# Earlier placement of the routing steps and first-expert token mixing, with the first-expert key-weight splits spread out, inside the receptance phase of a raw Bass MoE token-shift kernel

A Trainium2 kernel in raw Bass, reviewed for correctness before it was run.

## The reference

~~~python
import numpy as np
import jax
import jax.numpy as jnp
def _softmax(x, axis=-1):
    return jax.nn.softmax(x, axis=axis)
def _gelu(x):
    return jax.nn.gelu(x, approximate=True)
def _silu(x):
    return jax.nn.silu(x)
def _sigmoid(x):
    return jax.nn.sigmoid(x)
def _layernorm(x, axis=-1, eps=1e-05):
    m = jnp.mean(x, axis=axis, keepdims=True)
    v = jnp.var(x, axis=axis, keepdims=True)
    return (x - m) / jnp.sqrt(v + eps)
def _scatter_add(tgt, idx, src, axis=0):
    return tgt.at[idx].add(src)
def _segment_sum(src, seg, n):
    return jax.ops.segment_sum(src, seg, n)
kernel_name = 'mk_cond_resid_d1_seqx_r2_3a38c0'
def setup_inputs(seed: int=0):
    np.random.seed(seed)
    _w = jnp.asarray
    def _rec_inputs():
        import jax
        import jax.numpy as jnp
        _rk = jax.random.key(seed)
        x = -0.0003929 + 0.9999 * jax.random.normal(jax.random.fold_in(_rk, 1), (8, 1024, 512), jnp.float32)
        _lenS = 1024 - jax.random.randint(jax.random.fold_in(_rk, 7), (8,), 0, max(1, 1024 // 4) + 1, jnp.int32)
        _lenS2 = 1024 - jax.random.randint(jax.random.fold_in(_rk, 8), (8,), 0, max(1, 1024 // 4) + 1, jnp.int32)
        itok_BxS_2_50255 = jax.random.randint(jax.random.fold_in(_rk, 11), (8, 1024), 2, 25128, jnp.int32)
        cond_1024 = -0.00920427 + 1.00102 * jax.random.normal(jax.random.fold_in(_rk, 12), (8, 512), jnp.float32)
        return (x, itok_BxS_2_50255, cond_1024)
    x, itok_BxS_2_50255, cond_1024 = _rec_inputs()
    def _L0_cond_setup():
        import jax, jax.numpy as jnp
        import numpy as np
        HASH_PRIME = 5099
        MIN_CAPACITY = 4
        key = jax.random.key(seed)
        ks = jax.random.split(key, 8)
        B, T, D, F, E = (8, 1024, 512, 1024, 16)
        return {'x': jax.random.normal(ks[0], (B, T, D), dtype=jnp.float32), 'token_ids': jax.random.randint(ks[1], (B, T), 0, 50257, dtype=jnp.int32), 'shift_state': jax.random.normal(ks[2], (B, D), dtype=jnp.float32), 'time_maa_k': jax.random.uniform(ks[3], (D,), dtype=jnp.float32), 'time_maa_r': jax.random.uniform(ks[4], (D,), dtype=jnp.float32), 'w_recept': jax.random.normal(ks[5], (D, D), dtype=jnp.float32) * 0.02, 'w_key': jax.random.normal(ks[6], (E, D, F), dtype=jnp.float32) * 0.02, 'w_value': jax.random.normal(ks[7], (E, F, D), dtype=jnp.float32) * 0.02}
    _L0_cond_all = _L0_cond_setup()
    _L0_cond_in = {k: v for k, v in _L0_cond_all.items() if k in ('time_maa_k', 'time_maa_r', 'w_recept', 'w_key', 'w_value')}
    del _L0_cond_all
    return {'x': x, 'itok_BxS_2_50255': itok_BxS_2_50255, 'cond_1024': cond_1024, 'L0_cond_time_maa_k': _L0_cond_in['time_maa_k'], 'L0_cond_time_maa_r': _L0_cond_in['time_maa_r'], 'L0_cond_w_recept': _L0_cond_in['w_recept'], 'L0_cond_w_key': _L0_cond_in['w_key'], 'L0_cond_w_value': _L0_cond_in['w_value']}
def reference(x, itok_BxS_2_50255, cond_1024, L0_cond_time_maa_k, L0_cond_time_maa_r, L0_cond_w_recept, L0_cond_w_key, L0_cond_w_value):
    import jax
    import jax.numpy as jnp
    def _L0_cond_ref(x, token_ids, shift_state, time_maa_k, time_maa_r, w_recept, w_key, w_value):
        import jax, jax.numpy as jnp
        import numpy as np
        HASH_PRIME = 5099
        MIN_CAPACITY = 4
        B, T, D = x.shape
        E = w_key.shape[0]
        N = B * T
        C = max(MIN_CAPACITY, N // E)
        xprev = jnp.concatenate([shift_state[:, None, :], x[:, :-1]], axis=1)
        dxprev = xprev - x
        xk = x + dxprev * time_maa_k
        xr = x + dxprev * time_maa_r
        e_idx = token_ids.reshape(N).astype(jnp.int32) * HASH_PRIME % E
        onehot = (e_idx[:, None] == jnp.arange(E, dtype=jnp.int32)[None, :]).astype(jnp.int32)
        pos = jnp.take_along_axis(jnp.cumsum(onehot, axis=0), e_idx[:, None], axis=1)[:, 0] - 1
        keep = pos < C
        slot = jnp.where(keep, e_idx * C + pos, E * C)
        xk_flat = xk.reshape(N, D)
        buf = jnp.zeros((E * C + 1, D), dtype=x.dtype).at[slot].set(xk_flat)
        expert_in = buf[:E * C].reshape(E, C, D)
        h = jnp.square(jax.nn.relu(jnp.einsum('ecd,edf->ecf', expert_in, w_key)))
        expert_out = jnp.einsum('ecf,efd->ecd', h, w_value)
        out_pad = jnp.concatenate([expert_out.reshape(E * C, D), jnp.zeros((1, D), dtype=x.dtype)], axis=0)
        y = out_pad[slot].reshape(B, T, D)
        r = jax.nn.sigmoid(jnp.einsum('btd,ed->bte', xr, w_recept))
        return r * y
    x = x + _L0_cond_ref(x, itok_BxS_2_50255, cond_1024, L0_cond_time_maa_k, L0_cond_time_maa_r, L0_cond_w_recept, L0_cond_w_key, L0_cond_w_value)
    return x
_drawn_inputs = setup_inputs
def setup_inputs(seed=0):
    import zlib
    import numpy as np
    out = dict(_drawn_inputs(seed))
    spreads = {}
    factors = {'cond_1024': 8.0, 'L0_cond_time_maa_r': 8.0, 'L0_cond_w_recept': 6.101}
    for name, (base, spread) in spreads.items():
        noise = np.random.default_rng([zlib.crc32(name.encode()), seed]).standard_normal(out[name].shape)
        drawn = base * np.exp(spread * noise) if base else spread * noise
        out[name] = jnp.asarray(drawn.astype(out[name].dtype))
    for name, factor in factors.items():
        out[name] = (out[name] * factor).astype(out[name].dtype)
    return out
~~~

## The kernel before

This version passed the check below.

~~~python
import math
from contextlib import ExitStack
import concourse.bass as bass
from concourse import mybir
F32 = mybir.dt.float32
F32R = mybir.dt.float32r
BF16 = mybir.dt.bfloat16
I32 = mybir.dt.int32
ALU = mybir.AluOpType
ACT = mybir.ActivationFunctionType
AX_X = mybir.AxisListType.X
HASH_PRIME = 5099
P = 128
RAW_SLOTS = 3
H_SLOTS = 3
X_SLOTS = 3
BLOCK = 32
MIX_SLOTS = 5
def moe_token_shift(nc, x, pairs, xs_t, ids, maa_k, maa_r, w_recept_t, w_key, w_value, out, gates):
    B, T = ids.shape
    E, D, F = w_key.shape
    N = B * T
    C = N // E
    J = N // P
    ST = C // P
    A = N // P
    G = N // C
    Q = P // BLOCK
    DQ = D // Q
    SB = C // BLOCK
    GB = T // C
    KD, KF = D // P, F // P
    assert E & (E - 1) == 0 and E * C == N and T & (T - 1) == 0 and T % J == 0 and T % C == 0
    assert D == 512 and F == 2 * D and ST == KD == Q == 4 and KF == 8 and G == 16
    assert DQ == KD * BLOCK
    unhash = pow(HASH_PRIME, -1, E)
    CHUNK = F
    FPC = CHUNK // D
    NCH = KD + KF // FPC
    N_CONST = 8
    PE_COUNT, PE_DROP, PE_INVERT, PE_SPREAD = 15, 27, 48, 50
    DVE_ROUTE = (8, 10, 17, 19, 21, 23, 28, 30, 31, 33, 34, 36, 37, 39, 40, 42, 44, 49, 51)
    POOL_DIFF = [g * KD + k for g in range(1, 11) for k in (1, 3)]
    FIRST_XK = (60, 61, 62, 63)
    FIRST_KEY = (56, 57, 58, 59)
    with ExitStack() as ctx:
        def sb(name, shape, dt):
            return ctx.enter_context(nc.sbuf_tensor(name, shape, dt))
        def psum(name):
            return ctx.enter_context(nc.psum_tensor(name, [P, 512], F32))
        def sem(name):
            return ctx.enter_context(nc.semaphore(name))
        ident = sb("ident", [P, P], F32)
        maar = sb("maar", [P, KD], F32)
        maak = sb("maak", [P, KD], F32)
        sigmoid_table = sb("sigmoid_table", [P, 1], F32)
        mask = sb("mask", [P, A], F32)
        row_tok = sb("row_tok", [P, A], I32)
        row_pair = sb("row_pair", [P, E * SB], I32)
        raw = sb("raw", [P, RAW_SLOTS, CHUNK], F32)
        gate = sb("gate", [P, ST, D], F32)
        phase1_words = []
        with ExitStack() as phase1:
            def p1(name, shape, dt=F32):
                phase1_words.append(math.prod(shape[1:]))
                return phase1.enter_context(nc.sbuf_tensor(name, shape, dt))
            xT = p1("xT", [P, X_SLOTS, KD, 1 + C])
            wr_raw = p1("wr_raw", [P, KD, D])
            wr_hi = p1("wr_hi", [P, KD, D], F32R)
            wr_lo = p1("wr_lo", [P, KD, D], F32R)
            mix = p1("mix", [P, MIX_SLOTS, C])
            xr_hi = p1("xr_hi", [P, 2, KD, C], F32R)
            xr_lo = p1("xr_lo", [P, 2, KD, C], F32R)
        pair_odd = sb("pair_odd", [P, SB, 2 * DQ], F32)
        wv_hi = sb("wv_hi", [P, KF, D], F32R)
        wv_lo = sb("wv_lo", [P, KF, D], F32R)
        hid = sb("hid", [P, H_SLOTS, C], F32)
        h_hi = sb("h_hi", [P, KF, C], F32R)
        h_lo = sb("h_lo", [P, KF, C], F32R)
        sb("phase1_rest", [P, sum(phase1_words) - 4 * KF * C - H_SLOTS * C - SB * 2 * DQ], F32)
        with ExitStack() as routing:
            def rt(name, shape, dt=F32):
                return routing.enter_context(nc.sbuf_tensor(name, shape, dt))
            residue = rt("residue", [P, E], I32)
            residue_b = rt("residue_b", [P, E], BF16)
            segment = rt("segment", [P, E, J], BF16)
            onehot = rt("onehot", [P, E, J], BF16)
            cum = rt("cum", [P, E, J])
            prod = rt("prod", [P, E, J])
            tri = rt("tri", [P, P], BF16)
            ones = rt("ones", [P, P], BF16)
            totals = rt("totals", [P, E], BF16)
            drop_total = rt("drop_total", [P, 1], BF16)
            index_b = rt("index_b", [P, P, J], BF16)
            index_j = rt("index_j", [P, J], BF16)
            oh_b = rt("oh_b", [P, P, J], BF16)
            oh_a = rt("oh_a", [P, A, J], BF16)
            oh_aw = rt("oh_aw", [P, 2, A, J], BF16)
            b_b = rt("b_b", [P, J], BF16)
            a_b = rt("a_b", [P, J], BF16)
            wide = {name: rt(name, [P, J], dt) for name, dt in (
                ("id_i", I32), ("id_low", I32), ("id_low_b", BF16), ("e_i", I32), ("e_f", F32),
                ("slot_keep", F32), ("within", F32), ("keep", F32), ("drop", F32), ("drop_cum", F32),
                ("drop_rank", F32), ("slot_drop", F32), ("slot_diff", F32), ("slot_i", I32),
                ("b_i", I32), ("a_i", I32), ("ones_j", F32))}
            slot_base = rt("slot_base", [P, E])
            off = rt("off", [P, E])
            filled = rt("filled", [P, E])
            empty = rt("empty", [P, E])
            empty_incl = rt("empty_incl", [P, E])
            empty_excl = rt("empty_excl", [P, E])
            lane = rt("lane", [P, 1])
            slot_pos = rt("slot_pos", [P, ST])
            select = rt("select", [P, Q, Q, BLOCK])
            lane_i = rt("lane_i", [P, 1], I32)
            quarter_i = rt("quarter_i", [P, 1], I32)
            quarter = rt("quarter", [P, 1])
            tok_j = rt("tok_j", [P, A])
            tok_f = rt("tok_f", [P, A])
        id_i = wide["id_i"][:, :]
        wk_hi = sb("wk_hi", [P, KD, F], F32R)
        wk_lo = sb("wk_lo", [P, KD, F], F32R)
        xrow = sb("xrow", [P, ST, D], F32)
        pair_even = sb("pair_even", [P, SB, 2 * DQ], F32)
        prev_t = sb("prev_t", [P, 2, C], F32)
        cur_t = sb("cur_t", [P, 2, C], F32)
        xk_hi = sb("xk_hi", [P, KD, C], F32R)
        xk_lo = sb("xk_lo", [P, KD, C], F32R)
        pair = [pair_even, pair_odd]
        acc = [psum(f"acc{i}") for i in range(4)]
        rt_bank = psum("rt_bank")
        count_ps = rt_bank[:, 0:2 * E]
        drop_ps = rt_bank[:, 2 * E:2 * E + 1]
        inv_ps = rt_bank[:, P:P + 2 * A]
        tok_ps = rt_bank[:, 2 * P:2 * P + Q * A]
        s_ids = sem("s_ids")
        s_maar = sem("s_maar")
        s_maak = sem("s_maak")
        s_wrec = [sem(f"s_wrec{k}") for k in range(KD)]
        s_raw = [sem(f"s_raw{i}") for i in range(RAW_SLOTS)]
        s_x = [[sem(f"s_x{b}{k}") for k in range(KD)] for b in range(X_SLOTS)]
        s_store = [sem(f"s_store{t}") for t in range(ST)]
        s_cur = [sem(f"s_cur{t}") for t in range(ST)]
        s_pair = [sem(f"s_pair{b}") for b in range(2)]
        s_gat = [sem(f"s_gat{t}") for t in range(ST)]
        s_scat = [sem(f"s_scat{t}") for t in range(ST)]
        s_zero = sem("s_zero")
        s_ident = sem("s_ident")
        s_table = sem("s_table")
        s_const = sem("s_const")
        s_index = sem("s_index")
        s_route = sem("s_route")
        s_totals = sem("s_totals")
        s_drops = sem("s_drops")
        s_count = sem("s_count")
        s_oh = sem("s_oh")
        s_inv = sem("s_inv")
        s_tok = sem("s_tok")
        s_spread = sem("s_spread")
        s_rows = sem("s_rows")
        s_wrhi = sem("s_wrhi")
        s_wrlo = sem("s_wrlo")
        s_diff = sem("s_diff")
        s_pool_diff = sem("s_pool_diff")
        s_mix = sem("s_mix")
        s_rhi = sem("s_rhi")
        s_rlo = sem("s_rlo")
        s_R = sem("s_R")
        s_sig = sem("s_sig")
        s_whi = sem("s_whi")
        s_wlo = sem("s_wlo")
        s_block = sem("s_block")
        s_xdiff = sem("s_xdiff")
        s_xk = sem("s_xk")
        s_xhi = sem("s_xhi")
        s_xlo = sem("s_xlo")
        s_U = sem("s_U")
        s_relu = sem("s_relu")
        s_sq = sem("s_sq")
        s_hhi = sem("s_hhi")
        s_hlo = sem("s_hlo")
        s_D = sem("s_D")
        s_y = sem("s_y")
        s_res = sem("s_res")
        block = ctx.enter_context(nc.Block())
        @block.sync
        def _(sp):
            def load_group(g, k):
                if g >= X_SLOTS:
                    sp.wait_ge(s_mix, KD * (g - X_SLOTS) + k + 1)
                first = g * C + g // GB
                sp.dma_start(xT[:, g % X_SLOTS, k, :],
                             xs_t[k * P:(k + 1) * P, first:first + 1 + C]).then_inc(
                                 s_x[g % X_SLOTS][k], 16)
            def store_gates(g):
                for t in range(ST):
                    sp.wait_ge(s_sig, g * ST + t + 1)
                    sp.dma_start(gates[g * C + t * P:g * C + (t + 1) * P, :],
                                 gate[:, t, :]).then_inc(s_store[t], 16)
            key = w_key.rearrange("e (k p) f -> e k p f", p=P)
            value = w_value.rearrange("e (c i p) d -> e c p i d", p=P, i=FPC)
            def load_weight(n):
                e, c = divmod(n, NCH)
                if n >= RAW_SLOTS:
                    sp.wait_ge(s_wlo, n - RAW_SLOTS + 1)
                slot = raw[:, n % RAW_SLOTS, :]
                if c < KD:
                    sp.dma_start(slot, key[e, c]).then_inc(s_raw[n % RAW_SLOTS], 16)
                else:
                    sp.dma_start(slot.rearrange("p (i d) -> p i d", i=FPC),
                                 value[e, c - KD]).then_inc(s_raw[n % RAW_SLOTS], 16)
            for k in range(KD):
                load_group(0, k)
                if k == 0:
                    sp.dma_start(maar[:, :], maa_r[:, :]).then_inc(s_maar, 16)
                sp.dma_start(wr_raw[:, k, :], w_recept_t[k * P:(k + 1) * P, :]).then_inc(s_wrec[k], 16)
            for k in range(KD):
                load_group(1, k)
            sp.dma_start(id_i, ids.rearrange("b (q j) -> (b q) j", j=J)).then_inc(s_ids, 16)
            sp.dma_start(maak[:, :], maa_k[:, :]).then_inc(s_maak, 16)
            for n in range(RAW_SLOTS):
                load_weight(n)
            for k in range(KD):
                load_group(2, k)
            for g in range(G):
                if g + X_SLOTS < G:
                    for k in range(KD):
                        load_group(g + X_SLOTS, k)
                for c in range(KD):
                    if FIRST_KEY[c] // KD == g:
                        load_weight(RAW_SLOTS + c)
                store_gates(g)
            for n in range(RAW_SLOTS + KD, E * NCH):
                load_weight(n)
        @block.gpsimd
        def _(pool):
            small_ints = {"allow_small_or_imprecise_dtypes": True}
            pool.memset(ident[:, :], 0.0).then_inc(s_zero, 1)
            pool.wait_ge(s_zero, 1)
            pool.affine_select(out=ident[:, :], in_=ident[:, :], compare_op=ALU.not_equal, fill=1.0,
                               base=0, pattern=[[-1, P]], channel_multiplier=1).then_inc(s_ident, 1)
            pool.iota(residue[:, :], [[unhash, E]], base=0, channel_multiplier=0).then_inc(s_table, 1)
            pool.memset(segment[:, :, :], 1.0).then_inc(s_zero, 1)
            pool.wait_ge(s_zero, 2)
            pool.memset(segment[:, :, 0:1], 0.0).then_inc(s_table, 1)
            pool.memset(tri[:, :], 1.0).then_inc(s_zero, 1)
            pool.memset(ones[:, :], 1.0).then_inc(s_const, 1)
            pool.wait_ge(s_zero, 3)
            pool.affine_select(out=tri[:, :], in_=tri[:, :], compare_op=ALU.is_gt, fill=0.0,
                               base=0, pattern=[[1, P]], channel_multiplier=-1).then_inc(s_const, 1)
            pool.iota(slot_base[:, :], [[C, E]], base=-1, channel_multiplier=0,
                      **small_ints).then_inc(s_const, 1)
            pool.memset(wide["ones_j"][:, :], 1.0).then_inc(s_const, 1)
            pool.iota(lane[:, :], [[0, 1]], base=0, channel_multiplier=1,
                      **small_ints).then_inc(s_const, 1)
            pool.iota(lane_i[:, :], [[0, 1]], base=0, channel_multiplier=1).then_inc(s_const, 1)
            pool.iota(slot_pos[:, :], [[P, ST]], base=0, channel_multiplier=1,
                      **small_ints).then_inc(s_const, 1)
            pool.iota(index_j[:, :], [[1, J]], base=0, channel_multiplier=0,
                      **small_ints).then_inc(s_const, 1)
            pool.iota(index_b[:, :, :], [[1, P], [0, J]], base=0, channel_multiplier=0,
                      **small_ints).then_inc(s_index, 1)
            def gather(table, e, t, rows, dst, s):
                a = e * ST + t
                pool.indirect_dma_start(dst, None, table,
                                        bass.IndirectOffsetOnAxis(rows[:, a:a + 1], 0)).then_inc(s, 16)
            def gather_cur(e, t):
                if e > 0:
                    pool.wait_ge(s_scat[t], 16 * e)
                gather(x, e, t, row_tok, xrow[:, t, :], s_cur[t])
            def gather_gate(e, t):
                if e > 0:
                    pool.wait_ge(s_res, (e - 1) * ST + t + 1)
                gather(gates, e, t, row_tok, gate[:, t, :], s_gat[t])
            def gather_pairs(e):
                if e >= 2:
                    pool.wait_ge(s_block, 2 * KD * (e - 1))
                for i in range(SB):
                    a = e * SB + i
                    pool.indirect_dma_start(pair[e % 2][:, i, :], None, pairs,
                                            bass.IndirectOffsetOnAxis(row_pair[:, a:a + 1], 0)).then_inc(
                                                s_pair[e % 2], 16)
            def scatter(e, t):
                a = e * ST + t
                pool.wait_ge(s_res, e * ST + t + 1)
                pool.indirect_dma_start(out, bass.IndirectOffsetOnAxis(row_tok[:, a:a + 1], 0),
                                        xrow[:, t, :], None).then_inc(s_scat[t], 16)
            for n in POOL_DIFF:
                g, k = divmod(n, KD)
                pool.wait_ge(s_x[g % X_SLOTS][k], 16 * (g // X_SLOTS + 1))
                if n >= MIX_SLOTS:
                    pool.wait_ge(s_rlo, n - MIX_SLOTS + 1)
                x_chunk = xT[:, g % X_SLOTS, k, :]
                pool.tensor_tensor(mix[:, n % MIX_SLOTS, :], x_chunk[:, 0:C], x_chunk[:, 1:1 + C],
                                   ALU.subtract).then_inc(s_pool_diff, 1)
            pool.wait_ge(s_rows, 1)
            gather_pairs(0)
            for t in range(ST):
                gather_cur(0, t)
            pool.wait_ge(s_mix, G * KD)
            gather_pairs(1)
            for t in range(ST):
                pool.wait_ge(s_store[t], 16 * G)
            for t in range(ST):
                gather_gate(0, t)
            for e in range(E):
                if e + 2 < E:
                    gather_pairs(e + 2)
                for t in range(ST):
                    scatter(e, t)
                    if e + 1 < E:
                        gather_gate(e + 1, t)
                        if t > 0:
                            gather_cur(e + 1, t - 1)
                if e + 1 < E:
                    gather_cur(e + 1, ST - 1)
            for t in range(ST):
                pool.wait_ge(s_scat[t], 16 * E)
        def weight_dst(n, key, value):
            c = n % NCH
            return key[:, c, :] if c < KD else value[:, (c - KD) * FPC:(c - KD + 1) * FPC, :].rearrange(
                "p i d -> p (i d)")
        @block.scalar
        def _(act):
            def split_xr(g, k):
                n = g * KD + k
                act.wait_ge(s_mix, n + 1)
                if g >= 2:
                    act.wait_ge(s_R, ST * (g - 1))
                act.copy(xr_hi[:, g % 2, k, :], mix[:, n % MIX_SLOTS, :]).then_inc(s_rhi, 1)
            def sigmoids(g):
                for t in range(ST):
                    act.wait_ge(s_R, g * ST + t + 1)
                    if g > 0:
                        act.wait_ge(s_store[t], 16 * g)
                    act.activation(gate[:, t, :], acc[t][:, :], ACT.Sigmoid).then_inc(s_sig, 1)
            def split_weight(n):
                e, c = divmod(n, NCH)
                act.wait_ge(s_raw[n % RAW_SLOTS], 16 * (n // RAW_SLOTS + 1))
                if n == 0:
                    act.wait_ge(s_rows, 1)
                if e > 0 and c == 0:
                    act.wait_ge(s_U, KF * e)
                if e > 0 and c == KD:
                    act.wait_ge(s_D, ST * e)
                act.copy(weight_dst(n, wk_hi, wv_hi), raw[:, n % RAW_SLOTS, :]).then_inc(s_whi, 1)
            def split_xk(e, k):
                act.wait_ge(s_xk, e * KD + k + 1)
                if e > 0:
                    act.wait_ge(s_U, KF * e)
                act.copy(xk_hi[:, k, :], prev_t[:, k % 2, :]).then_inc(s_xhi, 1)
            def relu(n):
                act.wait_ge(s_U, n + 1)
                if n >= H_SLOTS:
                    act.wait_ge(s_hlo, n - H_SLOTS + 1)
                act.activation(hid[:, n % H_SLOTS, :], acc[n % 4][:, :], ACT.Relu).then_inc(s_relu, 1)
            def split_hidden(n):
                act.wait_ge(s_sq, n + 1)
                act.copy(h_hi[:, n % KF, :], hid[:, n % H_SLOTS, :]).then_inc(s_hhi, 1)
            def split_w_recept(k):
                act.wait_ge(s_wrec[k], 16)
                act.copy(wr_hi[:, k, :], wr_raw[:, k, :]).then_inc(s_wrhi, 1)
            act.wait_ge(s_ident, 1)
            act.activation(sigmoid_table[:, :], ident[:, 0:1], ACT.Sigmoid)
            for k in range(KD):
                split_w_recept(k)
                split_xr(0, k)
            for g in range(G):
                for k in range(KD):
                    if g + 1 < G:
                        split_xr(g + 1, k)
                    if g * KD + k in FIRST_KEY:
                        split_weight(FIRST_KEY.index(g * KD + k))
                    if g * KD + k in FIRST_XK:
                        split_xk(0, FIRST_XK.index(g * KD + k))
                    if k == min(g, KD - 1):
                        sigmoids(g)
            for e in range(E):
                for m in range(KF):
                    n = e * KF + m
                    relu(n)
                    if m > 0:
                        split_hidden(n - 1)
                    if m < NCH - KD:
                        split_weight(e * NCH + KD + m)
                split_hidden(n)
                if e + 1 < E:
                    w = (e + 1) * NCH
                    for k in range(KD):
                        split_weight(w + k)
                        split_xk(e + 1, k)
        @block.vector
        def _(dve):
            steps = [0]
            v = {name: t[:, :] for name, t in wide.items()}
            def step(ins, read_next=True):
                steps[0] += 1
                ins.then_inc(s_route, 1)
                if read_next:
                    dve.wait_ge(s_route, steps[0])
            def over_j(w):
                return w[:, :].unsqueeze(2).to_broadcast([P, w.shape[1], J])
            def over(w, n):
                return w.unsqueeze(1).to_broadcast([P, n, w.shape[1]])
            def by_slots(w):
                return w[:, :, :].rearrange("p e j -> p j e")
            def routing():
                dve.wait_ge(s_table, 1)
                step(dve.tensor_scalar(residue[:, :], residue[:, :], E - 1, None, ALU.bitwise_and))
                step(dve.tensor_copy(residue_b[:, :], residue[:, :]), False)
                dve.wait_ge(s_ids, 16)
                step(dve.tensor_scalar(v["id_low"], v["id_i"], E - 1, None, ALU.bitwise_and))
                step(dve.tensor_copy(v["id_low_b"], v["id_low"]))
                step(dve.tensor_tensor(onehot[:, :, :], over(v["id_low_b"], E), over_j(residue_b),
                                       ALU.is_equal))
                yield
                dve.wait_ge(s_table, 2)
                dve.wait_ge(s_const, N_CONST)
                step(dve.tensor_tensor_scan(cum[:, :, :].rearrange("p e j -> p (e j)"),
                                            segment[:, :, :].rearrange("p e j -> p (e j)"),
                                            onehot[:, :, :].rearrange("p e j -> p (e j)"), 0.0,
                                            ALU.mult, ALU.add))
                dve.tensor_copy(totals[:, :], cum[:, :, J - 1]).then_inc(s_totals, 1)
                step(dve.tensor_scalar(v["e_i"], v["id_low"], HASH_PRIME % E, None, ALU.mult))
                step(dve.tensor_scalar(v["e_i"], v["e_i"], E - 1, None, ALU.bitwise_and))
                step(dve.tensor_copy(v["e_f"], v["e_i"]), False)
                yield
                dve.wait_ge(s_count, 1)
                step(dve.tensor_tensor(off[:, :], count_ps[:, 0:E], slot_base[:, :], ALU.add), False)
                step(dve.tensor_scalar(filled[:, :], count_ps[:, E:2 * E], float(C), None, ALU.min))
                step(dve.tensor_tensor(cum[:, :, :], cum[:, :, :], over_j(off), ALU.add), False)
                step(dve.tensor_scalar(empty[:, :], filled[:, :], -1.0, float(C), ALU.mult, ALU.add))
                yield
                step(dve.tensor_tensor(prod[:, :, :], cum[:, :, :], onehot[:, :, :], ALU.mult), False)
                step(dve.tensor_tensor_scan(empty_incl[:, :], v["ones_j"][:, 0:E], empty[:, :], 0.0,
                                            ALU.mult, ALU.add))
                yield
                step(dve.tensor_reduce(v["slot_keep"], by_slots(prod), AX_X, ALU.add), False)
                step(dve.tensor_tensor(empty_excl[:, :], empty_incl[:, :], empty[:, :], ALU.subtract))
                yield
                step(dve.scalar_tensor_tensor(v["within"], v["e_f"], -float(C), v["slot_keep"],
                                              ALU.mult, ALU.add))
                step(dve.tensor_scalar(v["drop"], v["within"], float(C), None, ALU.is_ge))
                step(dve.tensor_tensor_scan(v["drop_cum"], v["ones_j"], v["drop"], 0.0, ALU.mult,
                                            ALU.add))
                dve.tensor_copy(drop_total[:, :], v["drop_cum"][:, J - 1:J]).then_inc(s_drops, 1)
                step(dve.tensor_scalar(v["keep"], v["within"], float(C), None, ALU.is_lt), False)
                yield
                dve.wait_ge(s_count, 2)
                step(dve.tensor_scalar(v["drop_rank"], v["drop_cum"], drop_ps[:, 0:1], -1.0,
                                       ALU.add, ALU.add))
                step(dve.tensor_tensor(prod[:, :, :], over(v["drop_rank"], E), over_j(empty_excl),
                                       ALU.is_ge))
                yield
                step(dve.tensor_tensor(prod[:, :, :], prod[:, :, :], over_j(filled), ALU.mult))
                yield
                step(dve.tensor_reduce(v["slot_drop"], by_slots(prod), AX_X, ALU.add))
                yield
                step(dve.tensor_tensor(v["slot_drop"], v["slot_drop"], v["drop_rank"], ALU.add))
                step(dve.tensor_tensor(v["slot_diff"], v["slot_keep"], v["slot_drop"], ALU.subtract))
                step(dve.tensor_tensor(v["slot_diff"], v["slot_diff"], v["keep"], ALU.mult))
                step(dve.tensor_tensor(v["slot_i"], v["slot_diff"], v["slot_drop"], ALU.add))
                step(dve.tensor_scalar(v["a_i"], v["slot_i"], P.bit_length() - 1, None,
                                       ALU.logical_shift_right), False)
                step(dve.tensor_scalar(v["b_i"], v["slot_i"], P - 1, None, ALU.bitwise_and))
                step(dve.tensor_copy(a_b[:, :], v["a_i"]), False)
                step(dve.tensor_copy(b_b[:, :], v["b_i"]))
                yield
                dve.wait_ge(s_index, 1)
                for q in range(4):
                    js = slice(q * J // 4, (q + 1) * J // 4)
                    step(dve.tensor_tensor(oh_b[:, :, js], over(b_b[:, js], P), index_b[:, :, js],
                                           ALU.is_equal), q == 3)
                    yield
                step(dve.tensor_tensor(oh_a[:, :, :], over(a_b[:, :], A), index_b[:, 0:A, :],
                                       ALU.is_equal))
                yield
                step(dve.tensor_scalar(oh_aw[:, 0, :, :], oh_a[:, :, :], lane[:, 0:1], None,
                                       ALU.mult), False)
                yield
                dve.tensor_tensor(oh_aw[:, 1, :, :], oh_a[:, :, :], over(index_j[:, :], A),
                                  ALU.mult).then_inc(s_oh, 1)
                step(dve.tensor_tensor(mask[:, :].rearrange("p (e t) -> p e t", t=ST),
                                       slot_pos[:, :].unsqueeze(1).to_broadcast([P, E, ST]),
                                       filled[:, :].unsqueeze(2).to_broadcast([P, E, ST]), ALU.is_lt),
                     False)
                yield
                dve.wait_ge(s_ident, 1)
                step(dve.tensor_copy(select[:, :, :, :],
                                     ident[:, :].rearrange("p (b r) -> p b r", b=Q).unsqueeze(2)
                                     .to_broadcast([P, Q, Q, BLOCK])), False)
                dve.wait_ge(s_inv, 1)
                step(dve.tensor_copy(tok_j[:, :], inv_ps[:, A:2 * A]))
                dve.scalar_tensor_tensor(tok_f[:, :], inv_ps[:, 0:A], float(J), tok_j[:, :],
                                         ALU.mult, ALU.add).then_inc(s_tok, 1)
                dve.wait_ge(s_tok, 1)
                step(dve.tensor_copy(row_tok[:, :], tok_f[:, :]))
                step(dve.tensor_scalar(quarter_i[:, :], lane_i[:, :], BLOCK.bit_length() - 1, None,
                                       ALU.logical_shift_right))
                step(dve.tensor_copy(quarter[:, :], quarter_i[:, :]))
                yield
                dve.wait_ge(s_spread, 1)
                dve.tensor_scalar(row_pair[:, :].rearrange("p (a b) -> p b a", b=Q),
                                  tok_ps[:, :].rearrange("p (b a) -> p b a", b=Q), float(Q),
                                  quarter[:, 0:1], ALU.mult, ALU.add).then_inc(s_rows, 1)
                yield
            def mix_xr(g, k):
                n = g * KD + k
                slot = mix[:, n % MIX_SLOTS, :]
                here = xT[:, g % X_SLOTS, k, 1:1 + C]
                pool_diffs = sum(m <= n for m in POOL_DIFF)
                dve.wait_ge(s_x[g % X_SLOTS][k], 16 * (g // X_SLOTS + 1))
                if n in POOL_DIFF:
                    dve.wait_ge(s_pool_diff, pool_diffs)
                else:
                    if n >= MIX_SLOTS:
                        dve.wait_ge(s_rlo, n - MIX_SLOTS + 1)
                    dve.tensor_tensor(slot, xT[:, g % X_SLOTS, k, 0:C], here,
                                      ALU.subtract).then_inc(s_diff, 1)
                    dve.wait_ge(s_diff, n + 1 - pool_diffs)
                dve.scalar_tensor_tensor(slot, slot, maar[:, k:k + 1], here,
                                         ALU.mult, ALU.add).then_inc(s_mix, 1)
            def split_xr(n):
                g, k = divmod(n, KD)
                dve.wait_ge(s_rhi, n + 1)
                dve.tensor_tensor(xr_lo[:, g % 2, k, :], mix[:, n % MIX_SLOTS, :],
                                  xr_hi[:, g % 2, k, :].bitcast(F32), ALU.subtract).then_inc(s_rlo, 1)
            def split_weight(n):
                dve.wait_ge(s_whi, n + 1)
                dve.tensor_tensor(weight_dst(n, wk_lo, wv_lo), raw[:, n % RAW_SLOTS, :],
                                  weight_dst(n, wk_hi, wv_hi).bitcast(F32), ALU.subtract).then_inc(s_wlo, 1)
            def mix_xk(e, c):
                n = e * KD + c
                prev, cur = prev_t[:, c % 2, :], cur_t[:, c % 2, :]
                if c == 0:
                    dve.wait_ge(s_pair[e % 2], 16 * SB * (e // 2 + 1))
                if n >= 2:
                    dve.wait_ge(s_xlo, n - 1)
                for half, dst in enumerate((prev, cur)):
                    first = half * DQ + c * BLOCK
                    dve.transpose(dst.rearrange("p (s r) -> p s r", r=BLOCK),
                                  pair[e % 2][:, :, first:first + BLOCK]).then_inc(s_block, 1)
                dve.wait_ge(s_block, 2 * n + 2)
                dve.tensor_tensor(prev, prev, cur, ALU.subtract).then_inc(s_xdiff, 1)
                dve.wait_ge(s_xdiff, n + 1)
                dve.scalar_tensor_tensor(prev, prev, maak[:, c:c + 1], cur,
                                         ALU.mult, ALU.add).then_inc(s_xk, 1)
            def split_xk(e, k):
                dve.wait_ge(s_xhi, e * KD + k + 1)
                dve.tensor_tensor(xk_lo[:, k, :], prev_t[:, k % 2, :], xk_hi[:, k, :].bitcast(F32),
                                  ALU.subtract).then_inc(s_xlo, 1)
            def square(n):
                dve.wait_ge(s_relu, n + 1)
                h = hid[:, n % H_SLOTS, :]
                dve.tensor_tensor(h, h, h, ALU.mult).then_inc(s_sq, 1)
            def split_hidden(n):
                dve.wait_ge(s_hhi, n + 1)
                dve.tensor_tensor(h_lo[:, n % KF, :], hid[:, n % H_SLOTS, :],
                                  h_hi[:, n % KF, :].bitcast(F32), ALU.subtract).then_inc(s_hlo, 1)
            def result(e, t):
                n = e * ST + t
                dve.wait_ge(s_D, n + 1)
                dve.wait_ge(s_gat[t], 16 * (e + 1))
                dve.wait_ge(s_cur[t], 16 * (e + 1))
                dve.scalar_tensor_tensor(gate[:, t, :], acc[t][:, :], mask[:, n:n + 1], gate[:, t, :],
                                         ALU.mult, ALU.mult).then_inc(s_y, 1)
                dve.wait_ge(s_y, n + 1)
                dve.tensor_tensor(xrow[:, t, :], gate[:, t, :], xrow[:, t, :], ALU.add).then_inc(s_res, 1)
            route = routing()
            dve.wait_ge(s_maar, 16)
            mixed = 0
            for r in range(-KD, G * KD):
                n = r + KD
                while mixed < min(G * KD, n + (1 if n == 0 else min(KD, 2 + max(0, r) // KD))):
                    mix_xr(*divmod(mixed, KD))
                    mixed += 1
                if r < 0:
                    dve.wait_ge(s_wrhi, n + 1)
                    dve.tensor_tensor(wr_lo[:, n, :], wr_raw[:, n, :], wr_hi[:, n, :].bitcast(F32),
                                      ALU.subtract).then_inc(s_wrlo, 1)
                if n < G * KD:
                    split_xr(n)
                if r in FIRST_KEY:
                    split_weight(FIRST_KEY.index(r))
                if r in DVE_ROUTE:
                    next(route)
                if r == FIRST_XK[1]:
                    dve.wait_ge(s_maak, 16)
                    mix_xk(0, 0)
                    mix_xk(0, 1)
                elif r > FIRST_XK[1]:
                    split_xk(0, FIRST_XK.index(r) - 2)
                    mix_xk(0, FIRST_XK.index(r))
            split_xk(0, KD - 2)
            split_xk(0, KD - 1)
            for e in range(E):
                for m in range(KF):
                    n = e * KF + m
                    square(n)
                    if m > 0:
                        split_hidden(n - 1)
                    if m < NCH - KD:
                        split_weight(e * NCH + KD + m)
                    elif m in (4, 6) and e + 1 < E:
                        mix_xk(e + 1, (m - 4) // 2)
                split_hidden(n)
                if e + 1 == E:
                    for t in range(ST):
                        result(e, t)
                    continue
                w = (e + 1) * NCH
                split_weight(w)
                split_xk(e + 1, 0)
                mix_xk(e + 1, 2)
                result(e, 0)
                split_weight(w + 1)
                split_xk(e + 1, 1)
                mix_xk(e + 1, 3)
                result(e, 1)
                split_weight(w + 2)
                split_xk(e + 1, 2)
                result(e, 2)
                split_weight(w + 3)
                split_xk(e + 1, 3)
                result(e, 3)
        @block.tensor
        def _(pe):
            def triple(bank, hi, lo, m_hi, m_lo, first, last):
                pe.matmul(bank[:, :], hi, m_hi, start=first, stop=False)
                pe.matmul(bank[:, :], hi, m_lo, start=False, stop=False)
                return pe.matmul(bank[:, :], lo, m_hi, start=False, stop=last)
            def receptance(g, k):
                pe.wait_ge(s_rlo, g * KD + k + 1)
                if g == 0:
                    pe.wait_ge(s_wrlo, k + 1)
                for t in range(ST):
                    if g > 0 and k == 0:
                        pe.wait_ge(s_sig, (g - 1) * ST + t + 1)
                    rows = slice(t * P, (t + 1) * P)
                    mm = triple(acc[t], xr_hi[:, g % 2, k, rows], xr_lo[:, g % 2, k, rows],
                                wr_hi[:, k, :], wr_lo[:, k, :], k == 0, k == KD - 1)
                    if k == KD - 1:
                        mm.then_inc(s_R, 1)
            def count():
                pe.wait_ge(s_totals, 1)
                pe.matmul(count_ps[:, 0:E], tri[:, :], totals[:, :], start=True, stop=True)
                pe.matmul(count_ps[:, E:2 * E], ones[:, :], totals[:, :], start=True,
                          stop=True).then_inc(s_count, 1)
            def count_drops():
                pe.wait_ge(s_drops, 1)
                pe.matmul(drop_ps[:, 0:1], tri[:, :], drop_total[:, :], start=True,
                          stop=True).then_inc(s_count, 1)
            def invert():
                pe.wait_ge(s_oh, 1)
                for j in range(J):
                    mm = pe.matmul(inv_ps[:, 0:2 * A], oh_b[:, :, j],
                                   oh_aw[:, :, :, j].rearrange("p h a -> p (h a)"),
                                   start=(j == 0), stop=(j == J - 1))
                mm.then_inc(s_inv, 1)
            def spread():
                pe.wait_ge(s_tok, 1)
                for b in range(Q):
                    mm = pe.matmul(tok_ps[:, b * A:(b + 1) * A],
                                   select[:, b, :, :].rearrange("p q r -> p (q r)"), tok_f[:, :],
                                   start=True, stop=True)
                mm.then_inc(s_spread, 1)
            def up(e, m):
                n = e * KF + m
                if m >= 4:
                    pe.wait_ge(s_relu, n - 3)
                elif e == 0:
                    pe.wait_ge(s_sig, (G - 1) * ST + m + 1)
                else:
                    pe.wait_ge(s_y, (e - 1) * ST + m + 1)
                cols = slice(m * P, (m + 1) * P)
                for k in range(KD):
                    if m == 0:
                        pe.wait_ge(s_wlo, e * NCH + k + 1)
                        pe.wait_ge(s_xlo, e * KD + k + 1)
                    mm = triple(acc[m % 4], wk_hi[:, k, cols], wk_lo[:, k, cols], xk_hi[:, k, :],
                                xk_lo[:, k, :], k == 0, k == KD - 1)
                mm.then_inc(s_U, 1)
            def down(e, t):
                pe.wait_ge(s_relu, e * KF + 5 + t)
                rows = slice(t * P, (t + 1) * P)
                for k in range(KF):
                    if t == 0:
                        if k % FPC == 0:
                            pe.wait_ge(s_wlo, e * NCH + KD + k // FPC + 1)
                        pe.wait_ge(s_hlo, e * KF + k + 1)
                    mm = triple(acc[t], h_hi[:, k, rows], h_lo[:, k, rows], wv_hi[:, k, :], wv_lo[:, k, :],
                                k == 0, k == KF - 1)
                mm.then_inc(s_D, 1)
            for g in range(G):
                for k in range(KD):
                    receptance(g, k)
                    for part, at in ((count, PE_COUNT), (count_drops, PE_DROP),
                                     (invert, PE_INVERT), (spread, PE_SPREAD)):
                        if g * KD + k == at:
                            part()
            for e in range(E):
                for m in range(KF):
                    up(e, m)
                for t in range(ST):
                    down(e, t)
def kernel(**inputs):
    import numpy as _np
    import concourse.bacc as _bacc
    from concourse import mybir as _mybir
    from concourse.bass_utils import run_bass_kernel_spmd as _run
    x = _np.asarray(inputs["x"])
    cond = _np.asarray(inputs["cond_1024"])
    w_key = _np.asarray(inputs["L0_cond_w_key"])
    B, T, D = x.shape
    E, _, F = w_key.shape
    xs = _np.concatenate([cond[:, None, :], x], axis=1)
    q, c, r = P // BLOCK, D // P, BLOCK
    arrays = {
        "x": _np.ascontiguousarray(x).reshape(B * T, D),
        "pairs": _np.stack([xs[:, :-1].reshape(B, T, q, D // q), x.reshape(B, T, q, D // q)],
                           axis=3).reshape(B * T * q, 2 * D // q),
        "xs_t": _np.ascontiguousarray(xs.reshape(B * (T + 1), D).T),
        "token_ids": _np.ascontiguousarray(inputs["itok_BxS_2_50255"]),
        "time_maa_k": _np.ascontiguousarray(
            _np.asarray(inputs["L0_cond_time_maa_k"]).reshape(q, c, r).transpose(0, 2, 1)).reshape(P, c),
        "time_maa_r": _np.ascontiguousarray(
            _np.asarray(inputs["L0_cond_time_maa_r"]).reshape(c, P).T),
        "w_recept_t": _np.ascontiguousarray(_np.asarray(inputs["L0_cond_w_recept"]).T),
        "w_key": _np.ascontiguousarray(
            w_key.reshape(E, q, c, r, F).transpose(0, 2, 1, 3, 4)).reshape(E, D, F),
        "w_value": _np.ascontiguousarray(inputs["L0_cond_w_value"]),
    }
    nc = _bacc.Bacc("TRN2", target_bir_lowering=False, num_devices=1)
    args = [nc.dram_tensor(name, a.shape, _mybir.dt.from_np(a.dtype), kind="ExternalInput").ap()
            for name, a in arrays.items()]
    out = nc.dram_tensor("out", (B * T, D), _mybir.dt.float32, kind="ExternalOutput").ap()
    gates = nc.dram_tensor("gates", (B * T, D), _mybir.dt.float32, kind="Internal").ap()
    moe_token_shift(nc, *args, out, gates)
    r = _run(nc, [arrays], core_ids=[0])
    return r.results[0]["out"].reshape(B, T, D)
~~~

## The change

The kernel interleaves routing, the first expert's key-weight splits and the first expert's token mixing with the 64 receptance chunks of phase 1. This version moves the routing steps and their matmuls several chunks earlier, so that the row indices and the first gathers are ready sooner. The first expert's mixing and hi/lo splits then run from chunk 55 on, and the key-weight splits are spread over chunks 57 to 62, so that the expert phase starts with its operands in place. The Pool engine gives up the two differences of group 1 to leave it time for its constants.

~~~diff
--- before.py
+++ after.py
@@ -37,13 +37,13 @@
     CHUNK = F
     FPC = CHUNK // D
     NCH = KD + KF // FPC
     N_CONST = 8
-    PE_COUNT, PE_DROP, PE_INVERT, PE_SPREAD = 15, 27, 48, 50
-    DVE_ROUTE = (8, 10, 17, 19, 21, 23, 28, 30, 31, 33, 34, 36, 37, 39, 40, 42, 44, 49, 51)
-    POOL_DIFF = [g * KD + k for g in range(1, 11) for k in (1, 3)]
-    FIRST_XK = (60, 61, 62, 63)
-    FIRST_KEY = (56, 57, 58, 59)
+    PE_COUNT, PE_DROP, PE_INVERT, PE_SPREAD = 11, 21, 40, 42
+    DVE_ROUTE = (6, 8, 13, 15, 17, 18, 23, 24, 25, 27, 28, 29, 31, 32, 33, 35, 36, 41, 43)
+    POOL_DIFF = [g * KD + k for g in range(2, 11) for k in (1, 3)]
+    FIRST_XK = (55, 56, 58, 59)
+    FIRST_KEY = (57, 60, 61, 62)
     with ExitStack() as ctx:
         def sb(name, shape, dt):
             return ctx.enter_context(nc.sbuf_tensor(name, shape, dt))
         def psum(name):
@@ -587,9 +587,9 @@
                 if r == FIRST_XK[1]:
                     dve.wait_ge(s_maak, 16)
                     mix_xk(0, 0)
                     mix_xk(0, 1)
-                elif r > FIRST_XK[1]:
+                elif r in FIRST_XK[2:]:
                     split_xk(0, FIRST_XK.index(r) - 2)
                     mix_xk(0, FIRST_XK.index(r))
             split_xk(0, KD - 2)
             split_xk(0, KD - 1)
~~~

## The check

The check is the build for the chip, then a run in the instruction-level simulator with its race detector on. The run must end, and the outputs must be finite and agree with the reference within bounds. The ways it can end:

A. it passes
B. a data race: two accesses to the same memory (SBUF, PSUM or DRAM) that nothing orders, a PSUM bank conflict among them
C. a semaphore race: a wait that different increments can meet, or an increment or clear that is not ordered with a wait and can change what the wait sees
D. deadlock or hang: instructions wait on each other for ever, whether the build finds the cycle, the simulator stops, or the run times out
E. NaN or inf turns up in an output or on the way
F. wrong values: finite, but they differ from the reference by more than the check allows
G. a read of memory that was never written or still holds another tile's data, or an access out of bounds
H. the build refuses the kernel: no space, an operand or instruction that the hardware rules do not allow, or a check of the builder such as low-precision accumulation
I. the chip stops the program with an error

## The review, before the run

**Routing order.** `DVE_ROUTE` still has 19 entries, and `routing()` still yields 19 times.
- Count: `s_totals` comes at r=8, the matmul at chunk 11, and the read at r=13.
- Drops: `s_drops` comes at r=18, the matmul at 21, and the read at r=23.
- Inversion: `s_oh` comes at r=36, the matmul at 40, and the read at r=41.
- Spread: `s_tok` comes at r=41, the matmul at 42, and the read at r=43.

Each PE part sits after its producer and before its consumer. PE chunk 40 needs only `s_rlo` 41 and sigmoids(9), which ACT runs at chunk 39. The `rt_bank` accesses stay serialised by `s_count`, `s_drops`, `s_oh`, `s_inv`, `s_tok` and `s_spread`.

**Pool differences.** The list now starts at g=2. DVE takes chunks 5 and 7. Both `dve.wait_ge(s_diff, n + 1 - pool_diffs)` and the `s_pool_diff` target are computed from the list, so the counts agree. Reuse of the five mix slots is still held by `s_rlo >= n-4`.

**Overlaid SBUF.** `wk_hi`, `xrow`, `pair_even`, `prev_t` and `xk_hi` lie over the routing tensors. Their first writes follow `s_rows`, directly or through `s_pair[0]`. `pair_odd` lies over `xT` and waits for `s_mix >= 64`. These are safe.

**Key weights.** With `FIRST_KEY = (57, 60, 61, 62)`, SP issues load 3 at g=14 and loads 4 to 6 at g=15. They wait for `s_wlo` 1 and 2 to 4. `store_gates(13)` and `store_gates(14)` precede those waits, and sigmoids(14) and (15) need nothing later. There is no cycle here.

**First-expert mixing.** `FIRST_XK = (55, 56, 58, 59)` moves this work into chunks where ACT still has receptance splits to do. The old values 60 to 63 lay in the last group. There `if g + 1 < G` is false on ACT and `if n < G * KD` is false on DVE, so neither engine had receptance splits left.

ACT at index 55 (g=13, k=3):
- `split_xr(14, 3)` is n=59 and brings `s_rhi` to 60.
- `split_xk(0, 0)` then blocks on `act.wait_ge(s_xk, e * KD + k + 1)`, that is `s_xk >= 1`.
- sigmoids(13) and index 56 come after this wait. Index 56 runs `split_xr(15, 0)`, which makes `s_rhi` 61.

DVE:
- At r=55, `split_xr(59)` needs `s_rhi >= 60`, which is met. Nothing on DVE keys on `FIRST_XK[0]`.
- At r=56, n=60. `mix_xr(15, 3)` can run, since it needs `s_rlo >= 59`.
- `if n < G * KD: split_xr(n)` then runs `dve.wait_ge(s_rhi, n + 1)`, that is `s_rhi >= 61`.
- Only after that does `if r == FIRST_XK[1]` call `mix_xk(0, 0)`, the first instruction sequence that increments `s_xk`.

ACT therefore waits for `s_xk` 1, which DVE would give after `s_rhi` 61. DVE waits for `s_rhi` 61, which ACT would give after `s_xk` 1. Both streams issue in program order, and no other engine increments either semaphore. The cycle is fixed by counts and does not depend on timing.

The rest stops behind it. PE at receptance(14, 0) wants `s_sig >= 53`. SP in `store_gates(13)` wants the same value. Pool passes `s_mix >= 64`, then waits for `s_store >= 256`.

**Later pairs.** ACT at 58 and 59 issues its own `split_xr` before `split_xk`. DVE at r=58 and 59 runs `split_xk(0,0)` and `mix_xk(0,2)`, then `split_xk(0,1)` and `mix_xk(0,3)`. Those would be consistent. The new `elif r in FIRST_XK[2:]` correctly skips r=57 and r=60 to 63. Calling the two `mix_xk` at r=55, after `split_xr(59)`, would break the cycle.

**Races and values before the stop.** No earlier access loses its ordering. Shapes, dtypes and arithmetic are unchanged, so the build has nothing new to refuse.

The least trusted place is ACT's `split_xk(0, 0)` at index 55 against DVE's `r == FIRST_XK[1]`.

A 2%, B 1%, C 1%, D 94%, E 0%, F 1%, G 1%, H 0%, I 0%.

Forecast: D.

## The result

The version deadlocked.

~~~text
DeadlockException: Deadlock detected!
simulate(): machine quiescent with 42 timeline(s) still parked — deadlock:
  core 0 I-2521: parked on SemWait { wait: SyncWait { sync_type: semaphore, id: 167, ant_name: Some("s_xk"), wait_mode: sem_ge_imm, wait_value: Some(1), wait_reg: None }, receive_overhead_ns: 8 }
  core 0 I-2523: parked on DeviceAcquire { device: Engine { engine: Activation, component: WAIT_STAGE }, role: OTHER, parts: DeviceParts { mask: 65535, mode: 0 } }
  core 0 I-283: parked on SemWait { wait: SyncWait { sync_type: semaphore, id: 162, ant_name: Some("s_sig"), wait_mode: sem_ge_imm, wait_value: Some(53), wait_reg: None }, receive_overhead_ns: 0 }
  core 0 I-4182: parked on SemWait { wait: SyncWait { sync_type: semaphore, id: 159, ant_name: Some("s_rhi"), wait_mode: sem_ge_imm, wait_value: Some(61), wait_reg: None }, receive_overhead_ns: 7 }
  core 0 I-4184: parked on DeviceAcquire { device: Engine { engine: DVE, component: WAIT_STAGE }, role: OTHER, parts: DeviceParts { mask: 65535, mode: 0 } }
  core 0 I-6795: parked on DeviceAcquire { device: Engine { engine: PE, component: WAIT_STAGE }, role: OTHER, parts: DeviceParts { mask: 65535, mode: 0 } }
  core 0 I-6795: parked on SemWait { wait: SyncWait { sync_type: semaphore, id: 162, ant_name: Some("s_sig"), wait_mode: sem_ge_imm, wait_value: Some(53), wait_reg: None }, receive_overhead_ns: 29 }
  core 0 I-6796: parked on DeviceAcquire { device: Engine { engine: PE, component: WAIT_STAGE }, role: OTHER, parts: DeviceParts { mask: 65535, mode: 0 } }
  core 0 I-6797: parked on DeviceAcquire { device: Engine { engine: PE, component: WAIT_STAGE }, role: OTHER, parts: DeviceParts { mask: 65535, mode: 0 } }
  core 0 I-6799: parked on DeviceAcquire { device: Engine { engine: PE, component: WAIT_STAGE }, role: OTHER, parts: DeviceParts { mask: 65535, mode: 0 } }
  core 0 I-6800: parked on DeviceAcquire { device: Engine { engine: PE, component: WAIT_STAGE }, role: OTHER, parts: DeviceParts { mask: 65535, mode: 0 } }
  core 0 I-6801: parked on DeviceAcquire { device: Engine { engine: PE, component: WAIT_STAGE }, role: OTHER, parts: DeviceParts { mask: 65535, mode: 0 } }
  core 0 I-6803: parked on DeviceAcquire { device: Engine { engine: PE, component: WAIT_STAGE }, role: OTHER, parts: DeviceParts { mask: 65535, mode: 0 } }
  core 0 I-6804: parked on DeviceAcquire { device: Engine { engine: PE, component: WAIT_STAGE }, role: OTHER, parts: DeviceParts { mask: 65535, mode: 0 } }
  core 0 I-6809: parked on DeviceAcquire { device: Engine { 
~~~

## The repair

A later version passed the same check. Against the failing version:

~~~diff
--- before.py
+++ after.py
@@ -41,8 +41,8 @@
     PE_COUNT, PE_DROP, PE_INVERT, PE_SPREAD = 11, 21, 40, 42
     DVE_ROUTE = (6, 8, 13, 15, 17, 18, 23, 24, 25, 27, 28, 29, 31, 32, 33, 35, 36, 41, 43)
     POOL_DIFF = [g * KD + k for g in range(2, 11) for k in (1, 3)]
-    FIRST_XK = (55, 56, 58, 59)
-    FIRST_KEY = (57, 60, 61, 62)
+    FIRST_XK = (57, 58, 59, 60)
+    FIRST_KEY = (56, 61, 62, 63)
     with ExitStack() as ctx:
         def sb(name, shape, dt):
             return ctx.enter_context(nc.sbuf_tensor(name, shape, dt))
@@ -371,8 +371,11 @@
                         split_xr(g + 1, k)
                     if g * KD + k in FIRST_KEY:
                         split_weight(FIRST_KEY.index(g * KD + k))
-                    if g * KD + k in FIRST_XK:
-                        split_xk(0, FIRST_XK.index(g * KD + k))
+                    if g * KD + k == FIRST_XK[0]:
+                        split_xk(0, 0)
+                        split_xk(0, 1)
+                    elif g * KD + k in FIRST_XK[1:3]:
+                        split_xk(0, 1 + FIRST_XK.index(g * KD + k))
                     if k == min(g, KD - 1):
                         sigmoids(g)
             for e in range(E):
@@ -584,15 +587,19 @@
                     split_weight(FIRST_KEY.index(r))
                 if r in DVE_ROUTE:
                     next(route)
-                if r == FIRST_XK[1]:
+                if r == FIRST_XK[0]:
                     dve.wait_ge(s_maak, 16)
                     mix_xk(0, 0)
                     mix_xk(0, 1)
-                elif r in FIRST_XK[2:]:
-                    split_xk(0, FIRST_XK.index(r) - 2)
-                    mix_xk(0, FIRST_XK.index(r))
-            split_xk(0, KD - 2)
-            split_xk(0, KD - 1)
+                elif r == FIRST_XK[1]:
+                    split_xk(0, 0)
+                    mix_xk(0, 2)
+                elif r == FIRST_XK[2]:
+                    split_xk(0, 1)
+                    mix_xk(0, 3)
+                elif r == FIRST_XK[3]:
+                    split_xk(0, 2)
+                    split_xk(0, 3)
             for e in range(E):
                 for m in range(KF):
                     n = e * KF + m
~~~

## Which parts matter

Each of these was run through the same check:

- only the part of the repair at lines 44 to 45 (from `FIRST_XK = (55, 56, 58, 59)`) of the failing version: deadlocked, as before
- only the part of the repair at lines 374 to 375 (from `if g * KD + k in FIRST_XK:`) of the failing version: deadlocked, as before
- only the part of the repair at lines 587 to 587 (from `if r == FIRST_XK[1]:`) of the failing version: passed the check
- only the part of the repair at lines 591 to 595 (from `elif r in FIRST_XK[2:]:`) of the failing version: deadlocked, as before

## Why

**The lines.** The change sets `FIRST_XK = (55, 56, 58, 59)`. ACT starts first-expert mixing at `FIRST_XK[0]`, through `if g * KD + k in FIRST_XK:`. DVE starts it one chunk later, at `if r == FIRST_XK[1]:`. Both engines still have receptance splits to exchange at those chunks.

**ACT in code order.** Index 55 is g=13, k=3.
1. `split_xr(14, 3)` is n=59 and brings `s_rhi` to 60.
2. `split_xk(0, 0)` waits at `act.wait_ge(s_xk, e * KD + k + 1)` for `s_xk` 1.
3. `sigmoids(13)` would begin raising `s_sig` past 52.
4. Index 56 runs `split_xr(15, 0)`, n=60, which would bring `s_rhi` to 61.

**DVE in code order.**
1. At r=55, `split_xr(59)` needs `s_rhi` 60 and gets it.
2. At r=56, `mix_xr(15, 3)` runs.
3. `split_xr(60)` waits at `dve.wait_ge(s_rhi, n + 1)` for `s_rhi` 61.
4. `mix_xk(0, 0)` would raise `s_xk` to 1.

ACT's step 2 waits for DVE's step 4, which stands behind DVE's step 3. That step waits for ACT's step 4, which stands behind ACT's step 2. The counts fix the cycle whatever the timing.

**The message.** It shows `s_xk` with wait value 1 and `s_rhi` with wait value 61. In the code only ACT's `split_xk` waits on `s_xk`, and only DVE's `split_xr` waits on `s_rhi`, so the values name the two steps above. The two `s_sig` waits for 53 (13·4+1) are a consequence. Both `receptance(14, 0)` on PE and `store_gates(13)` on SP want that value from `sigmoids(13)`.

**Why the earlier values passed.** At 60 to 63, ACT is in g=15, where `if g + 1 < G` is false. DVE has n≥64, where `if n < G * KD` is false. The one-chunk lead of ACT over DVE met no receptance split behind either wait.

**What removes it.** Replacing `if r == FIRST_XK[1]:` by `if r == FIRST_XK[0]:` alone passed the check. At r=55, `mix_xk(0, 0)` and `mix_xk(0, 1)` then follow `split_xr(59)`, which needs only the `s_rhi` 60 that ACT gives before it waits. `s_xk` reaches 2, enough for ACT at 55 and 56. At 58 and 59 each engine does its receptance split first, then DVE gives `s_xk` 3 and 4. This is a cure: the order of the streams no longer closes a loop, and no check is weakened.

**What does not.**
- The new `FIRST_XK` and `FIRST_KEY` values alone deadlocked. By the code the cycle only moves: ACT at 57 has given `s_rhi` 62 and waits for `s_xk` 1, while DVE at r=58 needs `s_rhi` 63 first. The message of that run is not printed.
- ACT's regrouping alone deadlocked, since ACT still waits for `s_xk` 1 at 55.
- The rewritten `elif` chain alone deadlocked, since DVE's first `mix_xk` stays at r=56.

In the full repair these parts reschedule the first-expert mixing, its splits and the key-weight splits. `PE_COUNT` and its neighbours, `DVE_ROUTE` and `POOL_DIFF` stay as in the failing version, so they are not at fault.

**Not settled.** The tool text is cut off, so Pool's place in the stall is not seen. No run compares the speed of the one-line version with that of the full repair.

## On a chip

A chip would hang too: each engine runs its own instruction stream and synchronises only through semaphores, and here neither increment can ever be issued. This rests on the code's counts and on the Trainium skill's "Debugging Trainium Hangs", which lists an unsatisfiable set of semaphore waits as a cause of hangs; no chip run is shown.

## The review in hindsight

The review named the fault and the letter. The deciding step was writing out both streams around chunks 55 and 56 with real counts. It noticed that "Nothing on DVE keys on `FIRST_XK[0]`", and that `split_xr(60)` stands before `mix_xk(0, 0)` in the DVE loop body. That gave ACT waiting for `s_xk` 1 and DVE for `s_rhi` 61, the two values the tool printed. Its `s_sig` value of 53 for PE and SP also matches.

It explained why the same offset had been harmless at 60 to 63, by the two end-of-range guards. It also judged the later pairs at 58 and 59 consistent. Its proposed cure, calling the two `mix_xk` at r=55 after `split_xr(59)`, is the one-line part that passed when run alone.

Its statement about Pool waiting for `s_store` 256 follows from the code but lies beyond the printed part of the message. No real flaw shows.

## What to carry to other kernels

When work shared by two in-order engines is moved to earlier trips of hand-written streams, list each engine's waits and increments in code order around the new trip, and check that the two waits do not each stand before the increment that the other needs. Look for a schedule in which one engine waits for an item a trip before the other produces it: it can be harmless at the end of a loop, where guards switch off the rest of the traffic, and can deadlock earlier. Choosing other trip numbers need not help while that offset remains, as the run with only the new constants shows.
